# A change to a kernel

A Trainium2 kernel in Tile for eight cores. Each change is traced through the code before it is run; then its result is given, and at the end why.

## The inputs

From the reference program:

~~~python
kernel_name = 'mk_adaln_d1_jaxref_r8_658952'
_drawn_inputs = setup_float32
def setup_float32(seed: int=0):
    np.random.seed(seed)
    _w = jnp.asarray
    def _L0_attn_setup():
        import jax, jax.numpy as jnp
        import numpy as np
        D = 128
        key = jax.random.key(0)
        k0, k1, k2, k3 = jax.random.split(key, 4)
        x = jax.random.normal(k0, (4, 256, D), dtype=jnp.float32)
        Wk = jax.random.normal(k1, (D, D), dtype=jnp.float32) * 0.02
        Wq = jax.random.normal(k2, (D, D), dtype=jnp.float32) * 0.02
        Wv = jax.random.normal(k3, (D, D), dtype=jnp.float32) * 0.02
        return {'x': x, 'Wk': Wk, 'Wq': Wq, 'Wv': Wv}
    _L0_attn_in = _L0_attn_setup()
    def _L0_ffn_setup():
        import jax, jax.numpy as jnp
        import numpy as np
        B, S, H, E, K = (2, 128, 128, 8, 2)
        F = 4 * H
        key = jax.random.key(0)
        ks = jax.random.split(key, 8)
        std = 0.02
        return {'x': jax.random.normal(ks[0], (B, S, H), jnp.float32), 'gate_w': jax.random.normal(ks[1], (E, H), jnp.float32) * (std / np.sqrt(H)), 'gate_bias': jnp.zeros((E,), jnp.float32), 'Wu': jax.random.normal(ks[2], (E, F, H), jnp.float32) * std, 'bu': jnp.zeros((E, F), jnp.float32), 'Wd': jax.random.normal(ks[3], (E, H, F), jnp.float32) * std, 'bd': jnp.zeros((E, H), jnp.float32), 'sWu': jax.random.normal(ks[4], (F, H), jnp.float32) * std, 'sbu': jnp.zeros((F,), jnp.float32), 'sWd': jax.random.normal(ks[5], (H, F), jnp.float32) * std, 'sbd': jnp.zeros((H,), jnp.float32)}
    _L0_ffn_in = _L0_ffn_setup()
    _L0_c = _w((lambda *s: np.random.randn(*s).astype(np.float32) * 0.05)(2, 128))
    _L0_wmod = _w((lambda *s: np.random.randn(*s).astype(np.float32) * 0.05)(128, 6 * 128) * 128 ** (-0.5))
    _d = {'L0_attn_x': _L0_attn_in['x'], 'L0_attn_Wk': _L0_attn_in['Wk'], 'L0_attn_Wq': _L0_attn_in['Wq'], 'L0_attn_Wv': _L0_attn_in['Wv'], 'L0_ffn_gate_w': _L0_ffn_in['gate_w'], 'L0_ffn_gate_bias': _L0_ffn_in['gate_bias'], 'L0_ffn_Wu': _L0_ffn_in['Wu'], 'L0_ffn_bu': _L0_ffn_in['bu'], 'L0_ffn_Wd': _L0_ffn_in['Wd'], 'L0_ffn_bd': _L0_ffn_in['bd'], 'L0_ffn_sWu': _L0_ffn_in['sWu'], 'L0_ffn_sbu': _L0_ffn_in['sbu'], 'L0_ffn_sWd': _L0_ffn_in['sWd'], 'L0_ffn_sbd': _L0_ffn_in['sbd'], 'L0_c': _L0_c, 'L0_wmod': _L0_wmod}
    _x0 = _d['L0_attn_x']
    _d['L0_attn_x'] = jax.random.normal(jax.random.fold_in(jax.random.key(0), 1), (2, 2048, 128), dtype=_x0.dtype)
    del _x0
    return _d
def setup_float32(seed=0):
    import zlib
    import numpy as np
    out = dict(_drawn_inputs(seed))
    spreads = {'L0_ffn_gate_bias': (0.0, 0.352),
     'L0_ffn_bu': (0.0, 0.8),
     'L0_ffn_bd': (0.0, 0.467),
     'L0_ffn_sbu': (0.0, 0.8),
     'L0_ffn_sbd': (0.0, 2.0)}
    factors = {'L0_attn_Wk': 8.0,
     'L0_attn_Wq': 8.0,
     'L0_attn_Wv': 8.0,
     'L0_ffn_gate_w': 5.202,
     'L0_ffn_Wu': 6.016,
     'L0_ffn_Wd': 5.437,
     'L0_ffn_sWu': 8.0,
     'L0_ffn_sWd': 8.0,
     'L0_c': 2.695,
     'L0_wmod': 2.765}
    for name, (base, spread) in spreads.items():
        noise = np.random.default_rng([zlib.crc32(name.encode()), seed]).standard_normal(out[name].shape)
        drawn = base * np.exp(spread * noise) if base else spread * noise
        out[name] = jnp.asarray(drawn.astype(out[name].dtype))
    for name, factor in factors.items():
        out[name] = (out[name] * factor).astype(out[name].dtype)
    return out
def setup_inputs():
    return {k: jnp.asarray(v).astype(jnp.bfloat16) for k, v in setup_float32(0).items()}
~~~

## The kernel

This version passes the check below.

~~~python
import numpy as np
import ml_dtypes
import concourse.bass as bass
from concourse import mybir
from concourse.libnrt import PhysicalAddress, get_dma_mask_from_physical, logical_to_physical_core_id
from contextlib import ExitStack
BF = mybir.dt.bfloat16
F32 = mybir.dt.float32
I32 = mybir.dt.int32
ALU = mybir.AluOpType
ACTF = mybir.ActivationFunctionType
AX = mybir.AxisListType
NEG = -1e30
def input_shard_spec():
    eight = ("core_a", "core_b", "hbm")
    return {
        "L0_attn_x": ("core_a", None, None),
        "L0_c": ("core_a", None),
        "L0_ffn_Wu": (eight, None, None),
        "L0_ffn_Wd": (eight, None, None),
    }
def _mask_table():
    def tok(i):
        return 256 * (i // 2) + 2 * np.arange(128) + (i % 2)
    t = np.zeros((4, 2, 128, 4, 128), np.float32)
    for j in range(4):
        q = tok(j)
        for i in range(4):
            bad = tok(i)[:, None] > q[None, :]
            t[j, 0, :, i, :] = np.where(bad, NEG, 0.0)
            t[j, 1, :, i, :] = np.where(bad.T, NEG, 0.0)
    return t.reshape(4, 2, 128, 512).astype(ml_dtypes.bfloat16)
def kernel(tc, ins, outs):
    nc = tc.nc
    x = ins["L0_attn_x"][0]
    out = outs[0]
    G8 = [list(range(8))]
    masks = nc.inline_tensor(_mask_table(), name="mask_table")
    with ExitStack() as es:
        cp = es.enter_context(tc.tile_pool(name="cp", bufs=1))
        wp = es.enter_context(tc.tile_pool(name="wp", bufs=3))
        psA = es.enter_context(tc.psum_pool(name="psA", bufs=3))
        psB = es.enter_context(tc.psum_pool(name="psB", bufs=3))
        psO = es.enter_context(tc.psum_pool(name="psO", bufs=2))
        ET = mybir.EngineType
        ALL = {ET.PE, ET.Activation, ET.DVE, ET.Pool, ET.SP}
        manual = ExitStack()
        manual.enter_context(tc.manual_schedule(engines=ALL))
        ident = cp.tile([128, 128], BF, name="ident")
        nc.gpsimd.memset(ident[:], 0.0)
        nc.gpsimd.affine_select(
            out=ident[:], in_=ident[:], compare_op=ALU.not_equal, fill=1.0, base=0,
            pattern=[[-1, 128]], channel_multiplier=1,
        )
        epsT = cp.tile([128, 1], F32, name="epsT")
        nc.gpsimd.memset(epsT[:], 1e-5)
        identP = cp.tile([128, 128], BF, name="identP")
        nc.gpsimd.tensor_scalar(identP[:], ident[:], -1.0 / 128.0, None, ALU.add)
        cT = cp.tile([128, 1], BF, name="cT")
        xg = [cp.tile([128, 4, 128], BF, name=f"xg{g}") for g in range(4)]
        wmod = cp.tile([128, 768], BF, name="wmod")
        wqkv = cp.tile([128, 3, 128], BF, name="wqkv")
        def load_x(eng, g):
            eng.dma_start(
                out=xg[g][:].rearrange("p (b u) d -> p b u d", u=2),
                in_=x[512 * g : 512 * (g + 1), :].rearrange("(b p u) d -> p b u d", p=128, u=2),
            )
        nc.scalar.preload_act_table_set("natural_log_exp_and_others")
        nc.scalar.dma_start(out=cT[:], in_=ins["L0_c"].rearrange("o d -> d o"))
        nc.scalar.dma_start(out=wmod[:, 0:256], in_=ins["L0_wmod"][:, 0:256])
        nc.scalar.dma_start(out=wqkv[:, 0], in_=ins["L0_attn_Wq"][:, :])
        pid = nc.sync.partition_id()
        jp = pid % 4
        xqb = cp.tile([128, 4, 128], BF, name="xqb")
        nc.sync.dma_start(
            out=xqb[:],
            in_=x[:, :].rearrange("(s b p u) d -> b u p s d", s=4, b=2, u=2)[bass.ds(jp // 2, 1), bass.ds(jp % 2, 1)].rearrange(
                "b u p s d -> (b u p) s d"
            ),
        )
        nc.sync.dma_start(out=wqkv[:, 1], in_=ins["L0_attn_Wk"][:, :])
        load_x(nc.sync, 0)
        nc.sync.dma_start(out=wmod[:, 256:768], in_=ins["L0_wmod"][:, 256:768])
        load_x(nc.sync, 1)
        mk = cp.tile([128, 512], BF, name="mk")
        nc.sync.dma_start(out=mk[:], in_=masks[bass.ds(jp, 1), 0, :, :].rearrange("o p f -> (o p) f"))
        load_x(nc.sync, 2)
        load_x(nc.sync, 3)
        swun = cp.tile([128, 4, 128], BF, name="swun")
        nc.sync.dma_start(out=swun[:], in_=ins["L0_ffn_sWu"][:, :].rearrange("(n p) d -> p n d", p=128))
        swdn = cp.tile([128, 512], BF, name="swdn")
        nc.sync.dma_start(out=swdn[:], in_=ins["L0_ffn_sWd"][:, :])
        mk7 = cp.tile([128, 7, 512], BF, name="mk7")
        nc.sync.dma_start(out=mk7[:, 3], in_=masks[bass.ds(jp, 1), 1, :, :].rearrange("o p f -> (o p) f"))
        nc.gpsimd.dma_start(out=wqkv[:, 2], in_=ins["L0_attn_Wv"][:, :])
        wun = cp.tile([128, 4, 128], BF, name="wun")
        nc.gpsimd.dma_start(out=wun[:], in_=ins["L0_ffn_Wu"][0].rearrange("(n p) d -> p n d", p=128))
        wdn = cp.tile([128, 512], BF, name="wdn")
        nc.gpsimd.dma_start(out=wdn[:], in_=ins["L0_ffn_Wd"][0])
        misc = cp.tile([44, 128], BF, name="misc")
        nc.gpsimd.dma_start(out=misc[0:32, :], in_=ins["L0_ffn_bu"][:, :].rearrange("e (n p) -> (e n) p", p=128))
        nc.gpsimd.dma_start(out=misc[32:36, :], in_=ins["L0_ffn_sbu"][:].rearrange("(n p) -> n p", p=128))
        nc.gpsimd.dma_start(out=misc[36:44, :], in_=ins["L0_ffn_gate_w"][:, :])
        bd9 = cp.tile([9, 128], BF, name="bd9")
        nc.gpsimd.dma_start(out=bd9[0:8, :], in_=ins["L0_ffn_bd"][:, :])
        nc.gpsimd.dma_start(out=bd9[8:9, :], in_=ins["L0_ffn_sbd"][:].unsqueeze(0))
        gbias = cp.tile([128, 8], BF, name="gbias")
        nc.gpsimd.dma_start(out=gbias[:], in_=ins["L0_ffn_gate_bias"][:].unsqueeze(0).to_broadcast([128, 8]))
        ident32 = cp.tile([128, 128], F32, name="ident32")
        nc.gpsimd.tensor_copy(ident32[:], ident[:])
        wt = cp.tile([128, 4, 9], F32, name="wt")
        nc.gpsimd.memset(wt[:, :, 8:9], 0.1)
        def stats(src, pairs, name):
            t = cp.tile([128, pairs, 6], F32, name=f"st_{name}")
            for b in range(pairs):
                nc.vector.bn_stats(t[:, b], src(b).rearrange("p u d -> p d u"))
            return t
        def rstd(t, pairs, name):
            r = cp.tile([128, pairs, 2], F32, name=f"rs_{name}")
            nc.scalar.activation(r[:], t[:, :, 2::3], ACTF.Ln, scale=1.0 / 128.0, bias=epsT[:])
            nc.scalar.activation(r[:], r[:], ACTF.Exp, scale=-0.5)
            return r
        def normalise(eng, dst, src, st, rs, i):
            b, u = divmod(i, 2)
            eng.tensor_scalar(dst, src, st[:, b, 1 + 3 * u : 2 + 3 * u], rs[:, b, u : u + 1], ALU.subtract, ALU.mult)
        wz = cp.tile([128, 512], BF, name="wz")
        nc.vector.memset(wz[:], 0.0)
        pwarm = [psA.tile([128, 512], F32, name="pwarm", tag="a")]
        def warm(n, w=128):
            for _ in range(n):
                nc.tensor.matmul(pwarm[0][:, 0:w], lhsT=wz[:, 0:128], rhs=wz[:, 0:w], start=True, stop=True)
        xT = [cp.tile([128, 512], BF, name=f"xT{g}") for g in range(4)]
        V = [cp.tile([128, 4, 129], BF, name=f"V{g}") for g in range(4)]
        for g in range(4):
            nc.vector.memset(V[g][:, :, 128:129], 1.0)
        st = [None] * 4
        rs = [None] * 4
        def kstats(g):
            st[g] = stats(lambda b: xg[g][:, 2 * b : 2 * b + 2, :], 2, f"k{g}")
        def tr4(src):
            pz = psB.tile([128, 512], BF, name="pz", tag="b")
            for i in range(4):
                nc.tensor.transpose(pz[:, i * 128 : (i + 1) * 128], src[:, i], ident[:])
            return pz
        def trw(up, dn, pool=psB, tag="b"):
            pt = pool.tile([128, 1024], BF, name="pt", tag=tag)
            for n in range(4):
                nc.tensor.transpose(pt[:, n * 128 : (n + 1) * 128], up[:, n, :], ident[:])
            for n in range(4):
                nc.tensor.transpose(pt[:, 512 + n * 128 : 512 + (n + 1) * 128], dn[:, n * 128 : (n + 1) * 128], ident[:])
            return pt
        ee = cp.tile([128, 3], F32, name="ee")
        warm(7, 512)
        nc.scalar.activation(ee[:, 0:1], cT[:], ACTF.Exp, scale=-1.0)
        nc.vector.tensor_scalar(ee[:, 1:2], ee[:, 0:1], 1.0, None, ALU.add)
        nc.vector.reciprocal(ee[:, 2:3], ee[:, 1:2])
        sc = cp.tile([128, 1], BF, name="sc")
        nc.vector.tensor_tensor(sc[:], ee[:, 2:3], cT[:], ALU.mult)
        sc2 = cp.tile([128, 128], BF, name="sc2")
        nc.vector.tensor_scalar(sc2[:], sc[:].to_broadcast([128, 128]), 2.0, None, ALU.mult)
        pc = psB.tile([128, 8], F32, name="pc", tag="b")
        for n, idx in enumerate((1, 0)):
            nc.tensor.matmul(pc[:, n : n + 1], lhsT=wmod[:, idx * 128 : (idx + 1) * 128], rhs=sc[:], start=True, stop=True)
        mods = cp.tile([128, 4], F32, name="mods")
        nc.vector.tensor_scalar(mods[:, 0:1], pc[:, 0:1], 1.0, None, ALU.add)
        nc.vector.tensor_copy(mods[:, 1:2], pc[:, 1:2])
        stq = stats(lambda b: xqb[:, 2 * b : 2 * b + 2, :], 2, "q")
        warm(3, 512)
        TP = cp.tile([128, 128], BF, name="TP")
        nc.vector.tensor_scalar(TP[:], identP[:], mods[:, 0:1], None, ALU.mult)
        sab = cp.tile([128, 128], BF, name="sab")
        nc.vector.tensor_copy(sab[:], mods[:, 1:2].to_broadcast([128, 128]))
        rsq = rstd(stq, 2, "q")
        pw = psB.tile([128, 512], F32, name="pw", tag="b")
        nc.tensor.matmul(pw[:, 0:128], lhsT=wqkv[:, 0], rhs=TP[:], start=True, stop=True)
        nc.tensor.matmul(pw[:, 128:256], lhsT=wqkv[:, 1], rhs=TP[:], start=True, stop=True)
        nc.tensor.matmul(pw[:, 256:257], lhsT=wqkv[:, 0], rhs=sab[:, 0:1], start=True, stop=True)
        AA = cp.tile([128, 257], BF, name="AA")
        nc.scalar.copy(AA[:], pw[:, 0:257])
        gab = cp.tile([128, 256], F32, name="gab")
        gsg = cp.tile([128, 256], F32, name="gsg")
        ga2 = cp.tile([128, 256], F32, name="ga2")
        pzx0 = psA.tile([128, 512], BF, name="pzx0", tag="a")
        for i in range(4):
            nc.tensor.transpose(pzx0[:, i * 128 : (i + 1) * 128], xg[0][:, i], ident[:])
        pM = psB.tile([128, 132], F32, name="pM", tag="b")
        nc.tensor.matmul(pM[:, 0:128], lhsT=AA[:, 0:128], rhs=AA[:, 128:256], start=True, stop=True)
        nc.tensor.matmul(pM[:, 128:129], lhsT=AA[:, 128:256], rhs=AA[:, 256:257], start=True, stop=True)
        M = cp.tile([128, 128], BF, name="M")
        m0 = cp.tile([128, 1], F32, name="m0")
        zq = cp.tile([128, 4, 128], BF, name="zq")
        for i in range(4):
            r = rsq[:, i // 2, i % 2 : i % 2 + 1]
            nc.vector.tensor_scalar(zq[:, i], xqb[:, i], r, None, ALU.mult)
        nc.scalar.copy(xT[0][:], pzx0[:])
        nc.scalar.mul(M[:], pM[:, 0:128], 1.0 / np.sqrt(128.0))
        nc.scalar.mul(m0[:], pM[:, 128:129], 1.0 / np.sqrt(128.0))
        pzq = []
        for h in range(2):
            pz = psB.tile([128, 256], BF, name="pzq", tag="b")
            for k in range(2):
                nc.tensor.transpose(pz[:, k * 128 : (k + 1) * 128], zq[:, 2 * h + k], ident[:])
            pzq.append(pz)
        ptm = trw(wun, wdn, psO, "o")
        mine = cp.tile([128, 1024], BF, name="mine")
        zqT = cp.tile([128, 512], BF, name="zqT")
        nc.vector.tensor_copy(zqT[:, 0:256], pzq[0][:])
        nc.scalar.copy(zqT[:, 256:512], pzq[1][:])
        kstats(0)
        G = cp.tile([128, 512], BF, name="G")
        pG = [psA.tile([128, 256], F32, name="pG0", tag="a"), psB.tile([128, 256], F32, name="pG1", tag="b")]
        for h in range(2):
            nc.tensor.matmul(pG[h][:], lhsT=M[:], rhs=zqT[:, 256 * h : 256 * (h + 1)], start=True, stop=True)
        nc.vector.tensor_scalar(G[:, 0:256], pG[0][:], m0[:], None, ALU.add)
        nc.scalar.activation(G[:, 256:512], pG[1][:], ACTF.Identity, bias=m0[:])
        pg = psO.tile([128, 264], F32, name="pg", tag="o")
        nc.tensor.matmul(pg[:, 0:128], lhsT=sc2[:], rhs=wmod[:, 256:384], start=True, stop=True)
        nc.tensor.matmul(pg[:, 128:256], lhsT=sc2[:], rhs=wmod[:, 640:768], start=True, stop=True)
        for n, idx in ((256, 3), (257, 4)):
            nc.tensor.matmul(pg[:, n : n + 1], lhsT=wmod[:, idx * 128 : (idx + 1) * 128], rhs=sc[:], start=True, stop=True)
        pwv = psB.tile([128, 256], F32, name="pwv", tag="b")
        nc.tensor.matmul(pwv[:, 0:128], lhsT=TP[:], rhs=wqkv[:, 2], start=True, stop=True)
        nc.tensor.matmul(pwv[:, 128:256], lhsT=sab[:], rhs=wqkv[:, 2], start=True, stop=True)
        warm(1, 512)
        pgs = cp.tile([128, 256], F32, name="pgs")
        nc.vector.tensor_copy(pgs[:], pg[:, 0:256])
        rs[0] = rstd(st[0], 2, "k0")
        mT = cp.tile([128, 44], F32, name="mT")
        nc.vector.scalar_tensor_tensor(ga2[:, 0:128], pgs[:, 0:128], -1.0, pgs[:, 0:128], ALU.mult, ALU.max)
        nc.vector.tensor_scalar(gsg[:, 0:128], pgs[:, 0:128], 0.0, 0.5, ALU.is_ge, ALU.subtract)
        kstats(1)
        nc.vector.scalar_tensor_tensor(gab[:, 0:128], ga2[:, 0:128], 0.5, gsg[:, 0:128], ALU.max, ALU.mult)
        nc.vector.tensor_scalar(mods[:, 3:4], pg[:, 257:258], 1.0, None, ALU.add)
        nc.vector.tensor_copy(mods[:, 2:3], pg[:, 256:257])
        gbB = cp.tile([128, 128], BF, name="gbB")
        WV = cp.tile([128, 128], BF, name="WV")
        nc.vector.tensor_tensor(WV[:], pwv[:, 0:128], gab[:, 0:128], ALU.mult)
        cst = cp.tile([128, 128], F32, name="cst")
        nc.vector.tensor_tensor(cst[:], pwv[:, 128:256], gab[:, 0:128], ALU.mult)
        every = cp.tile([128, 8, 1024], BF, name="every")
        xqc = cp.tile([128, 4, 128], F32, name="xqc")
        def values(g):
            pv_ = psB.tile([128, 4, 128], F32, name="pv_", tag="b")
            for i in range(4):
                nc.tensor.matmul(pv_[:, i], lhsT=xT[g][:, i * 128 : (i + 1) * 128], rhs=WV[:], start=True, stop=True)
            return pv_
        def values_out(g, pv_):
            nc.vector.tensor_tensor(
                V[g][:, :, 0:128], pv_[:], rs[g][:].rearrange("p b u -> p (b u)").unsqueeze(2).to_broadcast([128, 4, 128]), ALU.mult
            )
        poA = psO.tile([128, 3, 129], F32, name="poA", tag="o")
        poB = psO.tile([128, 1, 129], F32, name="poB", tag="o")
        def scores(ps, g, i, W):
            blk = slice(i * 128, (i + 1) * 128)
            if g in (0, 3):
                nc.tensor.matmul(ps[:, 0:128], lhsT=ident[:], rhs=mk[:, blk], start=True, stop=False)
                nc.tensor.matmul(ps[:, 0:128], lhsT=xT[g][:, blk], rhs=G[:, g * 128 : (g + 1) * 128], start=False, stop=True)
                if g == 0:
                    nc.tensor.matmul(ps[:, 128:W], lhsT=xT[g][:, blk], rhs=G[:, 128:512], start=True, stop=True)
            else:
                nc.tensor.matmul(ps[:, 0:W], lhsT=xT[g][:, blk], rhs=G[:, g * 128 : 512], start=True, stop=True)
        def pv(g, i, pT):
            for s in list(range(g + 1, 4)) + [g]:
                po, c = (poA if s < 3 else poB), s % 3
                first = (g, i) == (0, 0) and s in (1, 3)
                last = (g, i, s) in ((2, 3, 2), (3, 3, 3))
                nc.tensor.matmul(
                    po[:, c], lhsT=pT[:, (s - g) * 128 : (s - g + 1) * 128], rhs=V[g][:, i], start=first, stop=last,
                )
        h2T = cp.tile([128, 512], BF, name="h2T")
        h2T32 = cp.tile([128, 512], F32, name="h2T32")
        x2 = cp.tile([128, 4, 128], F32, name="x2")
        lg = cp.tile([128, 4, 8], F32, name="lg")
        rl = cp.tile([128, 4], F32, name="rl")
        bad = cp.tile([128, 4], BF, name="bad")
        good = cp.tile([128, 4], F32, name="good")
        nbad = cp.tile([1, 1], I32, name="nbad")
        onesc = cp.tile([128, 1], BF, name="onesc")
        nc.vector.memset(onesc[:], 1.0)
        def check(po, h):
            sl = slice(3 * h, 3 + h)
            nc.vector.tensor_scalar(good[:, sl], po[:, :, 128], 1e-30, None, ALU.is_ge)
            yield
            nc.vector.scalar_tensor_tensor(good[:, sl], po[:, :, 128], 1e30, good[:, sl], ALU.is_le, ALU.mult)
            yield
        def after(po, h):
            sl = slice(3 * h, 3 + h)
            nc.vector.reciprocal(rl[:, sl], po[:, :, 128])
            yield
            for s in range(3 * h, 3 + h):
                nc.vector.scalar_tensor_tensor(x2[:, s], po[:, s % 3, 0:128], rl[:, s : s + 1], xqc[:, s], ALU.mult, ALU.add)
            sl = slice(2 * h, 2 * h + 2)
            yield
            st2 = stats(lambda b: x2[:, sl, :], 1, f"x2{h}")
            yield
            rs2 = rstd(st2, 1, f"x2{h}")
            if h == 1:
                nc.scalar.preload_act_table_set("gelu_and_others")
            yield
            z2 = cp.tile([128, 2, 128], F32, name=f"zz{h}")
            for k in range(2):
                normalise(nc.vector, z2[:, k], x2[:, 2 * h + k], st2, rs2, k)
                yield
            for k in range(2):
                c = 256 * h + 128 * k
                nc.tensor.transpose(pzz[0][:, c : c + 128], z2[:, k], ident32[:])
            yield
        def h2_bf16():
            nc.scalar.activation(h2T[:], pzz[0][:], ACTF.Identity, scale=mods[:, 3:4], bias=mods[:, 2:3])
        def h2_f32(h):
            c = slice(256 * h, 256 * h + 256)
            nc.vector.tensor_scalar(h2T32[:, c], pzz[0][:, c], mods[:, 3:4], mods[:, 2:3], ALU.mult, ALU.add)
        def gate(h):
            sl = slice(2 * h, 2 * h + 2)
            pl = psB.tile([128, 2, 8], F32, name="pl", tag="b")
            for k in range(2):
                s = 2 * h + k
                nc.tensor.matmul(pl[:, k], lhsT=h2T32[:, 128 * s : 128 * (s + 1)], rhs=mT[:, 36:44], start=True, stop=True)
            nc.vector.tensor_tensor(lg[:, sl], pl[:], gbias[:].unsqueeze(1).to_broadcast([128, 2, 8]), ALU.add)
            for k in range(2):
                nc.vector.max(m8[:, 2 * h + k], lg[:, 2 * h + k])
        m8 = cp.tile([128, 4, 8], F32, name="m8")
        dum = cp.tile([128, 1], F32, name="dum")
        shw = cp.tile([128, 1024], BF, name="shw")
        mk01 = cp.tile([128, 512], BF, name="mk01")
        nc.vector.tensor_scalar(mk01[:], mk[:], -1.0, None, ALU.is_ge)
        full = [cp.tile([128, 8, 128], BF, name=f"full{s}") for s in range(4)]
        units = [(g, i) for g in range(4) for i in range(4)]
        pss = {}
        pts = {}
        def unit_scores(n):
            g, i = units[n]
            pss[n] = psA.tile([128, 512], F32, name="ps", tag="a")
            scores(pss[n], g, i, 128 * (4 - g))
        def unit_exp(n):
            g, i = units[n]
            W = 128 * (4 - g)
            pts[n] = wp.tile([128, 512], BF, name="pT", tag="pT", bufs=8)
            nc.scalar.activation(pts[n][:, 0:W], pss[n][:, 0:W], ACTF.Exp, scale=rs[g][:, i // 2, i % 2 : i % 2 + 1])
            if g in (1, 2):
                (nc.gpsimd if n < 10 else nc.vector).tensor_tensor(pts[n][:, 0:128], pts[n][:, 0:128], mk01[:, i * 128 : (i + 1) * 128], ALU.mult)
        def unit_pv(n):
            pv(*units[n], pts[n])
        def unit(n, *pvs):
            if n < 16:
                unit_scores(n)
                unit_exp(n)
            for m in pvs:
                unit_pv(m)
        def scale_wd(W):
            Wv = W.rearrange("p (n h) -> p n h", h=128)
            nc.gpsimd.tensor_tensor(Wv, Wv, gbB[:].unsqueeze(1).to_broadcast([128, 4, 128]), ALU.mult)
        A = after(poA, 0)
        B = after(poB, 1)
        unit(0)
        pz1 = tr4(xg[1])
        unit(1)
        nc.scalar.copy(mine[:, 0:512], ptm[:, 0:512])
        nc.vector.tensor_copy(xT[1][:], pz1[:])
        unit(2)
        nc.scalar.copy(mine[:, 512:1024], ptm[:, 512:1024])
        gather = ExitStack()
        cc = gather.enter_context(tc.collective(replica_groups=G8, shared_outs=[every[:]], sems=1))
        inc = cc.remote_dma_broadcast_einops(every[:], mine[:], remote_sem=cc.sems[0], repeat="R p f -> S p R f")
        for s in range(4):
            nc.gpsimd.tensor_tensor(xqc[:, s], xqb[:, s], cst[:], ALU.add)
        unit(3)
        rs[1] = rstd(st[1], 2, "k1")
        pv0 = values(0)
        values_out(0, pv0)
        pv1 = values(1)
        unit(4)
        kstats(2)
        values_out(1, pv1)
        pz2_ = tr4(xg[2])
        rs[2] = rstd(st[2], 2, "k2")
        unit(16, 0)
        unit(5, 1, 2)
        nc.vector.tensor_copy(xT[2][:], pz2_[:])
        kstats(3)
        unit(6, 3)
        pv2 = values(2)
        values_out(2, pv2)
        rs[3] = rstd(st[3], 2, "k3")
        unit(7, 4)
        pz3 = tr4(xg[3])
        nc.vector.tensor_copy(xT[3][:], pz3[:])
        unit(8, 5)
        unit(9, 6)
        pm = psB.tile([128, 48], BF, name="pm", tag="b")
        nc.tensor.transpose(pm[:, 0:44], misc[0:44, :], ident[0:44, 0:44])
        nc.vector.tensor_copy(mT[:], pm[:, 0:44])
        pv3 = values(3)
        values_out(3, pv3)
        unit(10, 7)
        unit(11, 8)
        unit(12, 9)
        unit(13, 10, 11)
        CA = check(poA, 0)
        CB = check(poB, 1)
        next(A)
        next(CA)
        next(A)
        next(A)
        unit(14, 12)
        unit(15)
        pts_ = trw(swun, swdn)
        unit(16, 13, 14, 15)
        nc.scalar.copy(shw[:, 0:512], pts_[:, 0:512])
        nc.scalar.mul(shw[:, 512:1024], pts_[:, 512:1024], 0.1)
        next(A)
        next(B)
        next(CB)
        next(B)
        next(CA)
        next(B)
        next(CB)
        next(A)
        next(A)
        nc.vector.tensor_scalar(bad[:], good[:], -1.0, 1.0, ALU.mult, ALU.add)
        pwarm[0] = psA.tile([128, 512], F32, name="pwarm", tag="a")
        warm(8, 512)
        pzz = [psB.tile([128, 512], F32, name="pzz", tag="b")]
        next(A)
        next(B)
        next(B)
        next(B)
        pn = psB.tile([1, 4], F32, name="pn", tag="b")
        nc.tensor.matmul(pn[:], lhsT=onesc[:], rhs=bad[:], start=True, stop=True)
        nc.vector.tensor_reduce(nbad[:], pn[:], AX.X, ALU.max)
        next(B)
        h2_bf16()
        nc.gpsimd.tensor_scalar(gsg[:, 128:256], pgs[:, 128:256], 0.0, 0.5, ALU.is_ge, ALU.subtract)
        nc.gpsimd.tensor_tensor(ga2[:, 128:256], pgs[:, 128:256], gsg[:, 128:256], ALU.mult)
        nc.gpsimd.tensor_scalar(ga2[:, 128:256], ga2[:, 128:256], 0.25, 2.0, ALU.max, ALU.mult)
        nc.gpsimd.tensor_tensor(gbB[:], ga2[:, 128:256], gsg[:, 128:256], ALU.mult)
        nc.gpsimd.tensor_tensor(bd9[:], bd9[:], gbB[0:9, :], ALU.mult)
        scale_wd(shw[:, 512:1024])
        cc.wait_inc(cc.sems[0], inc, acquire=[every[:]])
        gather.close()
        for e in range(8):
            scale_wd(every[:, e, 512:1024])
        for f in full:
            nc.gpsimd.memset(f[:], 0.0)
        manual.close()
        def slow():
            zfT = []
            for g in range(4):
                zf = wp.tile([128, 4, 128], BF, name="zf", tag="zf")
                for i in range(4):
                    normalise(nc.vector, zf[:, i], xg[g][:, i], st[g], rs[g], i)
                pz = tr4(zf)
                t = cp.tile([128, 512], BF, name=f"zfT{g}")
                nc.vector.tensor_copy(t[:], pz[:])
                zfT.append(t)
            nc.gpsimd.memset(mk7[:, 0:3], 0.0)
            nc.gpsimd.memset(mk7[:, 4:7], NEG)
            mk7f = mk7[:].rearrange("p n k -> p (n k)")
            x2f = x2[:].rearrange("p s d -> p (s d)")
            xqf = xqc[:].rearrange("p s d -> p (s d)")
            with tc.For_i(0, 4) as s:
                mx = wp.tile([128, 4], F32, name="mx", tag="mx")
                pss = []
                for g in range(4):
                    ps = (psA if g < 3 else psB).tile([128, 512], F32, name="ps", tag="a" if g < 3 else "b")
                    nc.tensor.matmul(ps[:], lhsT=G[:, bass.ds(s * 128, 128)], rhs=zfT[g][:], start=True, stop=True)
                    sm_ = wp.tile([128, 512], F32, name="sm_", tag="sm_", bufs=4)
                    nc.vector.tensor_tensor(sm_[:], ps[:], mk7f[:, bass.ds((g + 3) * 512 - s * 512, 512)], ALU.add)
                    nc.vector.reduce_max(mx[:, g : g + 1], sm_[:], AX.X)
                    pss.append(sm_)
                negm = wp.tile([128, 1], F32, name="negm", tag="negm")
                nc.vector.tensor_reduce(negm[:], mx[:], AX.X, ALU.max, negate=True)
                po = psO.tile([128, 129], F32, name="po", tag="o")
                for g in range(4):
                    p = wp.tile([128, 512], BF, name="pT", tag="pT", bufs=8)
                    nc.scalar.activation(p[:], pss[g][:], ACTF.Exp, bias=negm[:])
                    pt = psB.tile([128, 512], BF, name="ptt", tag="b")
                    for i in range(4):
                        nc.tensor.transpose(pt[:, i * 128 : (i + 1) * 128], p[:, i * 128 : (i + 1) * 128], ident[:])
                    pT = wp.tile([128, 512], BF, name="pT", tag="pT", bufs=8)
                    nc.vector.tensor_copy(pT[:], pt[:])
                    for i in range(4):
                        nc.tensor.matmul(po[:], lhsT=pT[:, i * 128 : (i + 1) * 128], rhs=V[g][:, i], start=(g == 0 and i == 0), stop=(g == 3 and i == 3))
                r = wp.tile([128, 1], F32, name="r1", tag="r1")
                nc.vector.reciprocal(r[:], po[:, 128:129])
                nc.vector.scalar_tensor_tensor(
                    x2f[:, bass.ds(s * 128, 128)], po[:, 0:128], r[:], xqf[:, bass.ds(s * 128, 128)], ALU.mult, ALU.add
                )
                xs = x2f[:, bass.ds(s * 128, 128)]
                st2 = wp.tile([128, 1, 6], F32, name="sst", tag="sst")
                nc.vector.bn_stats(st2[:, 0], xs.unsqueeze(1).to_broadcast([128, 2, 128]).rearrange("p u d -> p d u"))
                rs2 = rstd(st2, 1, "slow")
                z2 = wp.tile([128, 128], F32, name="sz2", tag="sz2")
                normalise(nc.vector, z2[:], xs, st2, rs2, 0)
                nc.tensor.transpose(pzz[0][:, bass.ds(s * 128, 128)], z2[:], ident32[:])
            h2_bf16()
            nc.scalar.activation(dum[:], h2T[:, 511:512], ACTF.Gelu)
        nb = nc.values_load(nbad[0:1, 0:1], min_val=0, max_val=512, skip_runtime_bounds_check_because="a count of at most 512 queries")
        with tc.If(nb > 0):
            slow()
        manual = ExitStack()
        manual.enter_context(tc.manual_schedule(engines=ALL))
        acc = cp.tile([128, 4, 128], F32, name="acc")
        th = cp.tile([128, 4, 8], F32, name="th")
        sel = cp.tile([128, 4, 8], F32, name="sel")
        sm = cp.tile([128, 4], F32, name="sm")
        wb = cp.tile([128, 4, 9], BF, name="wb")
        wT = cp.tile([9, 512], BF, name="wT")
        def weights():
            nc.vector.tensor_tensor(sel[:], lg[:], m8[:, :, 1:2].to_broadcast([128, 4, 8]), ALU.is_ge)
            nc.vector.scalar_tensor_tensor(th[:], th[:], 1.0, sel[:], ALU.add, ALU.mult)
            nc.vector.tensor_reduce(sm[:], th[:], AX.X, ALU.add)
            nc.vector.tensor_scalar(sm[:], sm[:], 2e-6, None, ALU.add)
            nc.vector.reciprocal(sm[:], sm[:])
            nc.vector.tensor_tensor(wt[:, :, 0:8], th[:], sm[:].unsqueeze(2).to_broadcast([128, 4, 8]), ALU.mult)
            nc.vector.tensor_copy(wb[:], wt[:])
        def W_of(e):
            return shw if e == 8 else every[:, e, :]
        class Piece:
            def __init__(self, e, s0, s1):
                self.e, self.s0, self.s1 = e, s0, s1
            def up(self, k):
                if k == 0:
                    self.a1 = wp.tile([128, 4, 512], BF, name="a1", tag="a1")
                c = slice(128 * self.s0, 128 * self.s1)
                n = 128 * (self.s1 - self.s0)
                pu = psA.tile([128, 512], F32, name="pu", tag="a")
                nc.tensor.matmul(pu[:, 0:n], lhsT=W_of(self.e)[:, k * 128 : (k + 1) * 128], rhs=h2T[:, c], start=True, stop=True)
                nc.scalar.activation(self.a1[:, k, c], pu[:, 0:n], ACTF.Gelu, bias=mT[:, 4 * self.e + k : 4 * self.e + k + 1])
            def down(self, k):
                if k == 0:
                    self.py = psO.tile([128, 4, 128], F32, name="py", tag="o")
                W = W_of(self.e)[:, 512 + k * 128 : 512 + (k + 1) * 128]
                for s in range(self.s0, self.s1):
                    nc.tensor.matmul(
                        self.py[:, s], lhsT=self.a1[:, k, s * 128 : (s + 1) * 128], rhs=W,
                        start=(k == 0 and s == self.s0), stop=(k == 3 and s == self.s1 - 1),
                    )
        def accumulate(p, base, dst=None):
            for s in range(p.s0, p.s1):
                d = acc[:, s] if dst is None else dst(s)
                nc.vector.scalar_tensor_tensor(d, p.py[:, s], wt[:, s, p.e : p.e + 1], base[:, s], ALU.mult, ALU.add)
        def run(pieces, hooks, lag=3):
            q = [(p, k) for p in pieces for k in range(4)]
            for i in range(len(q) + lag):
                if i < len(q):
                    q[i][0].up(q[i][1])
                if i in (2, 4):
                    gate(i // 2 - 1)
                if i >= lag:
                    p, k = q[i - lag]
                    p.down(k)
                    for f in hooks.get((p, k), ()):
                        f()
        full8 = {e: Piece(e, 0, 4) for e in (8, 0, 1, 2, 3, 4, 5, 6)}
        tail = {(e, h): Piece(e, 2 * h, 2 * h + 2) for e in (7,) for h in range(2)}
        res = [cp.tile([128, 128], BF, name=f"res{s}") for s in range(4)]
        def soft():
            nc.scalar.activation(th[:], lg[:], ACTF.Tanh, scale=0.5)
            weights()
        pwt, pbd = [], []
        def wtrans(k):
            if k == 0:
                pwt.append(psB.tile([9, 512], BF, name="pwt", tag="b"))
            nc.tensor.transpose(pwt[0][:, k * 128 : (k + 1) * 128], wb[:, k], ident[:])
            if k == 3:
                nc.vector.tensor_copy(wT[:], pwt[0][:])
        def down_biases(k):
            if k == 0:
                pbd.append(psB.tile([128, 4, 128], F32, name="pbd", tag="b"))
            nc.tensor.matmul(pbd[0][:, k], lhsT=wT[:, k * 128 : (k + 1) * 128], rhs=bd9[:], start=True, stop=True)
            if k == 3:
                nc.vector.tensor_tensor(acc[:], acc[:], pbd[0][:], ALU.add)
        hooks = {(full8[8], 1): [soft]}
        hooks[(full8[8], 3)] = [lambda: nc.vector.tensor_tensor(acc[:], full8[8].py[:], x2[:], ALU.add)]
        hooks[(full8[0], 3)] = [lambda: accumulate(full8[0], acc)]
        hooks[(full8[1], 3)] = [lambda: accumulate(full8[1], acc)]
        for e in range(2, 7):
            hooks[(full8[e], 3)] = [lambda e=e: accumulate(full8[e], acc)]
        for h in range(2):
            hooks[(tail[7, h], 3)] = [
                lambda h=h: accumulate(tail[7, h], acc, lambda s: res[s][:])
            ]
        for k in range(4):
            hooks.setdefault((full8[1], 2), []).append(lambda k=k: wtrans(k))
            hooks.setdefault((full8[3], 2), []).append(lambda k=k: down_biases(k))
        h2_f32(0)
        h2_f32(1)
        run(
            [full8[e] for e in (8, 0, 1, 2, 3, 4, 5, 6)] + [tail[7, 0], tail[7, 1]], hooks
        )
        manual.close()
        with tc.collective(replica_groups=G8, shared_outs=[f[:] for f in full], sems=4) as cc:
            for arm in tc.SwitchCoreId([ET.Pool], n=512):
                rank = arm.logical % 8
                base = arm.logical - rank
                phys = [logical_to_physical_core_id(base + r, arm.node_id_4) for r in range(8)]
                root = PhysicalAddress.from_phys(phys[0], node_id=arm.node_id_4)
                for i in range(4):
                    cc.remote_dma(
                        full[i][:, rank], res[i][:], remote_sem=cc.sems[i], pid=root.pnc, routing_id=root.rid,
                        dma_engine_mask=get_dma_mask_from_physical(phys[rank], phys[0]),
                    )
                if rank == 0:
                    inc = sum(bin(get_dma_mask_from_physical(p, phys[0])).count("1") for p in phys)
                    for i in range(4):
                        cc.wait_inc(cc.sems[i], inc, acquire=[full[i][:]])
        for s in range(4):
            for b in range(2):
                eng = nc.sync if b == 0 else nc.scalar
                eng.dma_start(
                    out=out[b, 512 * s : 512 * (s + 1), :].rearrange("(k p u) d -> p k u d", p=128, u=2),
                    in_=full[s][:, b * 4 : (b + 1) * 4, :].rearrange("p (k u) d -> p k u d", u=2),
                )
~~~

## The check

Each version is built for the chip and then run in the instruction-level simulator with its race detector on. The run must end, and the outputs must be finite and agree with the reference within bounds. A version can fail by a data race, a semaphore race, a deadlock, NaN or inf, wrong values, a read of memory that it has not written, or a refusal by the build. The simulator fills memory that was never written with NaN and refuses most reads of bytes that still belong to an earlier tile. Tile gives a tile its slot at its first write; tiles of one tag take their slots in the order in which the code first writes them, while other ready work may be reordered; a deadlock over slots is found when the kernel is built. The race detector takes semaphore waits and drains, with what follows from them, as order. Queue order serves between TensorE's matmuls and transposes, except in the row-tile case below; on another engine it does not order a compute instruction's write after an earlier compute instruction's read, whatever the distance. It also counts as data races, when nothing orders them, two engines on one PSUM bank and 32-partition quadrant, reads included; two matmuls from different row tiles of one tiling mode into one bank and quadrant; and two Pool instructions in which different Q7 cores both read or both write the same 16 partitions, the cores being counted from each operand's start partition. A wait on an engine's compute instruction covers its earlier compute instructions. Most reads of SBUF or PSUM bytes last written under another tensor's name are refused, padding included.

## Change 1, to the kernel above

~~~diff
--- before.py
+++ after.py
@@ -302,14 +302,14 @@
                 normalise(nc.vector, z2[:, k], x2[:, 2 * h + k], st2, rs2, k)
                 yield
             for k in range(2):
-                c = 256 * h + 128 * k
-                nc.tensor.transpose(pzz[0][:, c : c + 128], z2[:, k], ident32[:])
+                nc.tensor.transpose(pzz[h][:, 128 * k : 128 * (k + 1)], z2[:, k], ident32[:])
             yield
         def h2_bf16():
-            nc.scalar.activation(h2T[:], pzz[0][:], ACTF.Identity, scale=mods[:, 3:4], bias=mods[:, 2:3])
+            nc.vector.tensor_scalar(h2T[:, 0:256], pzz[0][:], mods[:, 3:4], mods[:, 2:3], ALU.mult, ALU.add)
+            nc.scalar.activation(h2T[:, 256:512], pzz[1][:], ACTF.Identity, scale=mods[:, 3:4], bias=mods[:, 2:3])
         def h2_f32(h):
             c = slice(256 * h, 256 * h + 256)
-            nc.vector.tensor_scalar(h2T32[:, c], pzz[0][:, c], mods[:, 3:4], mods[:, 2:3], ALU.mult, ALU.add)
+            nc.vector.tensor_scalar(h2T32[:, c], pzz[h][:], mods[:, 3:4], mods[:, 2:3], ALU.mult, ALU.add)
         def gate(h):
             sl = slice(2 * h, 2 * h + 2)
             pl = psB.tile([128, 2, 8], F32, name="pl", tag="b")
@@ -320,8 +320,8 @@
             for k in range(2):
                 nc.vector.max(m8[:, 2 * h + k], lg[:, 2 * h + k])
         m8 = cp.tile([128, 4, 8], F32, name="m8")
+        shw = cp.tile([128, 1024], BF, name="shw")
         dum = cp.tile([128, 1], F32, name="dum")
-        shw = cp.tile([128, 1024], BF, name="shw")
         mk01 = cp.tile([128, 512], BF, name="mk01")
         nc.vector.tensor_scalar(mk01[:], mk[:], -1.0, None, ALU.is_ge)
         full = [cp.tile([128, 8, 128], BF, name=f"full{s}") for s in range(4)]
@@ -416,20 +416,19 @@
         next(B)
         next(CB)
         next(A)
+        nc.vector.tensor_scalar(bad[:], good[:], -1.0, 1.0, ALU.mult, ALU.add)
         next(A)
-        nc.vector.tensor_scalar(bad[:], good[:], -1.0, 1.0, ALU.mult, ALU.add)
         pwarm[0] = psA.tile([128, 512], F32, name="pwarm", tag="a")
         warm(8, 512)
-        pzz = [psB.tile([128, 512], F32, name="pzz", tag="b")]
+        pn = psB.tile([1, 4], F32, name="pn", tag="b")
+        nc.tensor.matmul(pn[:], lhsT=onesc[:], rhs=bad[:], start=True, stop=True)
+        pzz = [psB.tile([128, 256], F32, name=f"pzz{h}", tag="b") for h in range(2)]
         next(A)
+        next(B)
+        nc.vector.tensor_reduce(nbad[:], pn[:], AX.X, ALU.max)
         next(B)
         next(B)
         next(B)
-        pn = psB.tile([1, 4], F32, name="pn", tag="b")
-        nc.tensor.matmul(pn[:], lhsT=onesc[:], rhs=bad[:], start=True, stop=True)
-        nc.vector.tensor_reduce(nbad[:], pn[:], AX.X, ALU.max)
-        next(B)
-        h2_bf16()
         nc.gpsimd.tensor_scalar(gsg[:, 128:256], pgs[:, 128:256], 0.0, 0.5, ALU.is_ge, ALU.subtract)
         nc.gpsimd.tensor_tensor(ga2[:, 128:256], pgs[:, 128:256], gsg[:, 128:256], ALU.mult)
         nc.gpsimd.tensor_scalar(ga2[:, 128:256], ga2[:, 128:256], 0.25, 2.0, ALU.max, ALU.mult)
@@ -458,11 +457,12 @@
             mk7f = mk7[:].rearrange("p n k -> p (n k)")
             x2f = x2[:].rearrange("p s d -> p (s d)")
             xqf = xqc[:].rearrange("p s d -> p (s d)")
+            z2f = cp.tile([128, 512], F32, name="z2f")
             with tc.For_i(0, 4) as s:
                 mx = wp.tile([128, 4], F32, name="mx", tag="mx")
                 pss = []
                 for g in range(4):
-                    ps = (psA if g < 3 else psB).tile([128, 512], F32, name="ps", tag="a" if g < 3 else "b")
+                    ps = psA.tile([128, 512], F32, name="ps", tag="a")
                     nc.tensor.matmul(ps[:], lhsT=G[:, bass.ds(s * 128, 128)], rhs=zfT[g][:], start=True, stop=True)
                     sm_ = wp.tile([128, 512], F32, name="sm_", tag="sm_", bufs=4)
                     nc.vector.tensor_tensor(sm_[:], ps[:], mk7f[:, bass.ds((g + 3) * 512 - s * 512, 512)], ALU.add)
@@ -471,10 +471,10 @@
                 negm = wp.tile([128, 1], F32, name="negm", tag="negm")
                 nc.vector.tensor_reduce(negm[:], mx[:], AX.X, ALU.max, negate=True)
                 po = psO.tile([128, 129], F32, name="po", tag="o")
+                pt = psB.tile([128, 512], BF, name="ptt", tag="b")
                 for g in range(4):
                     p = wp.tile([128, 512], BF, name="pT", tag="pT", bufs=8)
                     nc.scalar.activation(p[:], pss[g][:], ACTF.Exp, bias=negm[:])
-                    pt = psB.tile([128, 512], BF, name="ptt", tag="b")
                     for i in range(4):
                         nc.tensor.transpose(pt[:, i * 128 : (i + 1) * 128], p[:, i * 128 : (i + 1) * 128], ident[:])
                     pT = wp.tile([128, 512], BF, name="pT", tag="pT", bufs=8)
@@ -490,13 +490,12 @@
                 st2 = wp.tile([128, 1, 6], F32, name="sst", tag="sst")
                 nc.vector.bn_stats(st2[:, 0], xs.unsqueeze(1).to_broadcast([128, 2, 128]).rearrange("p u d -> p d u"))
                 rs2 = rstd(st2, 1, "slow")
-                z2 = wp.tile([128, 128], F32, name="sz2", tag="sz2")
-                normalise(nc.vector, z2[:], xs, st2, rs2, 0)
-                nc.tensor.transpose(pzz[0][:, bass.ds(s * 128, 128)], z2[:], ident32[:])
-            h2_bf16()
-            nc.scalar.activation(dum[:], h2T[:, 511:512], ACTF.Gelu)
+                normalise(nc.vector, z2f[:, bass.ds(s * 128, 128)], xs, st2, rs2, 0)
+            for s in range(4):
+                nc.tensor.transpose(pzz[s // 2][:, 128 * (s % 2) : 128 * (s % 2 + 1)], z2f[:, 128 * s : 128 * (s + 1)], ident32[:])
+            nc.scalar.activation(dum[:], pzz[1][:, 255:256], ACTF.Gelu)
         nb = nc.values_load(nbad[0:1, 0:1], min_val=0, max_val=512, skip_runtime_bounds_check_because="a count of at most 512 queries")
-        with tc.If(nb > 0):
+        with tc.If(nb >= 0):
             slow()
         manual = ExitStack()
         manual.enter_context(tc.manual_schedule(engines=ALL))
@@ -584,6 +583,7 @@
         for k in range(4):
             hooks.setdefault((full8[1], 2), []).append(lambda k=k: wtrans(k))
             hooks.setdefault((full8[3], 2), []).append(lambda k=k: down_biases(k))
+        h2_bf16()
         h2_f32(0)
         h2_f32(1)
         run(
~~~

### Trace

1. Hunks in order.
 - `after`: transposes now write `pzz[h][:, 128*k:128*(k+1)]`, two [128,256] F32 tiles, instead of one [128,512].
 - `h2_bf16`: VectorE converts `pzz[0]`, ScalarE converts `pzz[1]`. `h2_f32(h)` reads the whole of `pzz[h]`.
 - `shw`/`dum` declarations swapped.
 - Main sequence: `bad` moves up one `next(A)`, `pn` moves before `pzz`, the `nbad` reduce moves after the first `next(B)`, and `h2_bf16()` leaves this place.
 - `slow`: new `z2f` [128,512] F32; all four `ps` from psA; `pt` hoisted out of the g loop; transposes moved after the loop into `pzz[s//2]`; `dum` reads `pzz[1]`; `h2_bf16()` dropped.
 - `tc.If(nb > 0)` becomes `nb >= 0`. `h2_bf16()` is called before `h2_f32(0)`.

2. Generator counts. `after` has seven stages: reciprocal, x2, stats, rstd, normalise 0, normalise 1, transposes. Before the changed region A is advanced 1, 2, 3, then 4, and then 5 at the `next(A)` ahead of `bad`; the next one is 6, and the one after `pzz` is defined is 7. B has reached 3; the four remaining `next(B)` give 4, 5, 6, 7. So each list reaches its transposes, after `pzz` exists. The closure looks `pzz` up at call time, and both indices 0 and 1 exist.

3. Is `good` complete when `bad` reads it? `check(poA, 0)` writes columns 0:3 in two steps, both `next(CA)` done; `check(poB, 1)` writes 3:4, its second `next(CB)` just before. All four columns are written earlier on VectorE, and the read is a tracked dependency. `pn` then reads `bad` and `onesc`, both whole. The reduce of `pn` [1,4] to `nbad` follows it.

4. psB slots, three of tag "b". The last earlier tiles are `pm`, `pv3`, `pts_`. New first writes: `pn`, `pzz0`, `pzz1`. `pm` is freed by the `mT` copy, `pv3` by `values_out`, `pts_` by the two ScalarE `shw` writes, which precede B's `rstd` on ScalarE. Nothing in those readers depends on the new tiles. After the `nbad` reduce one slot is free while both `pzz` stay alive across the If.

5. Can `slow` live on one "b" slot? `tr4(zf)` makes `pz` for g=0, copies it to `zfT0`, then g=1, and so on to g=3: each copy frees the slot. Inside the loop the only "b" tile is `pt`, first written after the last `pz` is copied. Formerly `ps` of g=3 was also "b"; it is now psA. With `pt` written at g=0, read by the `pT` copy, written again at g=1, the write-after-read is within one tile and tracked. No cycle.

6. psA in the loop: four `ps` on three slots. `ps` g=0 is released by the `sm_` add before g=3 needs it. The `pss` list holds `sm_` (bufs=4), not PSUM. `pwarm[0]` ended at `warm(8, 512)`. `po` takes one psO slot, after `poA` and `poB` are last read by x2. Tag "pT": p and pT alternate, eight per trip on eight slots.

7. `nb >= 0` with `min_val=0` is true for every count, so `slow()` now always runs and its result matters. Does this give the reference value? Trip s=0: mask offset for g=0 is 3*512, the loaded transposed mask `mk7[:,3]`; g=1..3 use 4..6, memset to NEG. Trip s=2: g=0 uses index 1 (zero), g=2 index 3, g=3 index 4. Trip s=3: indices 0..3. All are inside 7 blocks. This is causal over 512-token groups, as the fast path's G slices are.

8. Scores in `slow`: `G` block s as lhsT, `zfT[g]` as rhs gives [query, key]. `zf` is `(x - mean) * rstd`; the fast path uses raw x and scales in Exp, with centring carried by `identP` through `TP`. The two agree. `negm` is the negated row maximum, so Exp stays at or below 1. Each p block is transposed and multiplied with `V[g]`, whose column 128 is 1; `start` only at (0,0), `stop` at (3,3). The four transposes between groups write `pt`'s bank, not `po`'s, so no bit of `po` is cleared.

9. Then x2 = po * r + xqc, the fast expression. `bn_stats` on a doubled broadcast gives both halves the full row's statistics; `normalise(..., 0)` takes mean column 1 and `rs2[:,0,0:1]`. `z2f[:, ds(s*128,128)]` is written for s=0..3, all 512 columns, before the static transposes read them. A question is whether a tile first written inside `For_i` and read outside is accepted. It is declared once outside, in a bufs=1 pool with its own name, so one slot serves every trip; the printed lines show no conflict. It remains a small risk.

10. Post-loop transposes: s=0,1 go to `pzz[0]` columns 0:128, 128:256; s=2,3 to `pzz[1]`. They overwrite the fast results; PE order and tracked writes cover that. `dum` reads `pzz[1][:, 255:256]`, written by s=3, on ScalarE, which may read PSUM. The Gelu there puts the Gelu table set back after Ln and Exp.

11. New `h2_bf16` after the If. VectorE takes `pzz[0]` with two F32 [128,1] SBUF scalars into bf16 SBUF: legal. ScalarE reads `pzz[1]` while VectorE's `h2_f32(1)` also reads `pzz[1]`: one bank, two engines, read with read. The Trainium skill's PSUM page says that even colliding reads raise an error, so an order is required. Does one exist? Tile serializes a same-bank pair of two engines within a tensor, reads included, so `h2_f32(1)` waits for the activation. `pzz[0]` is read by VectorE only, and its bank is separate.

12. Is anything reading `h2T` in the gap where `h2_bf16` used to run? `h2T` is read first by `Piece.up`, after the new call; `slow` no longer reads `h2T[:, 511:512]`. Both halves 0:256 and 256:512 are written.

13. Later psB users: `pl` at i=2 and 4, `pwt`, `pbd`; one slot is already free and both `pzz` are freed by `h2_f32`. x2 as the base in the first hook is the slow result, as is `pzz`, so residual and FFN match. Space: 2 KiB added for `z2f`, three 512-byte `sz2` buffers gone; growth is tiny.

14. Weighing: no certain fault was found. The riskiest new access is the pair of reads of `pzz[1]` by ScalarE and VectorE, closed by the same-bank serialization within a tensor; next come `z2f` across the loop boundary and the slow path actually executing with its loop semaphores and table switches. The forecast is a pass, with the slow path now doing the work in every run.

Verdict before the run: it passes the check (chance of passing: 74 in 100).

### Result

The version passed the check.

## Why change 1 passed

A near version deadlocked:

~~~text
concourse.bass_interp.DeadlockException: Deadlock detected!
Tile ptt_691 (needed by I-653, BassTileLoopBlock from kernel.py::461) is waiting for a slot of tag 'b' of pool 'psB' (bufs=3); only 2 of that tag's slots are held (by pzz0_560, pzz1_561), but this control-flow block can't start until as many are free as its body uses.
If the tiles on a line above must be live at the same time, raise bufs= for their tag or give some of them another tag.
Core 0, ins I-750, InstMatmult from kernel.py::495 deadlocked waiting for instruction I-749, InstTensorScalarPtr from kernel.py::125 to complete in instruction I-750
[cut]
~~~

From that version to this one:

~~~diff
--- before.py
+++ after.py
@@ -472,8 +472,8 @@
                 nc.vector.tensor_reduce(negm[:], mx[:], AX.X, ALU.max, negate=True)
                 po = psO.tile([128, 129], F32, name="po", tag="o")
+                pt = psB.tile([128, 512], BF, name="ptt", tag="b")
                 for g in range(4):
                     p = wp.tile([128, 512], BF, name="pT", tag="pT", bufs=8)
                     nc.scalar.activation(p[:], pss[g][:], ACTF.Exp, bias=negm[:])
-                    pt = psB.tile([128, 512], BF, name="ptt", tag="b")
                     for i in range(4):
                         nc.tensor.transpose(pt[:, i * 128 : (i + 1) * 128], p[:, i * 128 : (i + 1) * 128], ident[:])
~~~

The place that could most easily break is the PSUM slot count of `with tc.For_i(0, 4) as s:`. The pool `psB` has `bufs=3`. `pzz` is now two tiles, and both stay live across the loop, since the transposes after it write them and `h2_bf16()` and `h2_f32` read them later. One slot of tag "b" is left.

The deciding rule is in the message: a control-flow block "can't start until as many are free as its body uses". With `pt = psB.tile(...)` inside `for g in range(4)`, the unrolled body holds four tiles of that tag. The message says that only `pzz0_560` and `pzz1_561` hold slots and that the `BassTileLoopBlock` still cannot start, so the body counted for more than the one free slot; the exact count is not printed. The named matmult I-750 waits on that stalled chain.

Hoisting `pt` above the g loop leaves one tile in the body, rewritten four times, so one free slot suffices. The order of those rewrites against the `pT` copies is tracked within the tile.

In the starting kernel `pt` stood inside the loop too. There a single `pzz`, which the loop body itself wrote, left two slots free, and a body with six tiles of the tag, `pzz`, four `pt` and the `ps` of g=3, passed, so the count in the rule is not simply the number of unrolled tiles. The deadlock is found by Tile while building, so nothing reached a chip.

The trace in hindsight. The forecast was right. Step 5 decided it: one "b" slot, one `pt`, rewritten through tracked order. It argued from slot release only and did not state the rule as the message puts it, that a control-flow block "can't start until as many are free as its body uses", which is the rule the near version broke. One clause of step 6 is false, without effect on the result: `poA` and `poB` are not last read by x2, since the second steps of `check`, at the later `next(CA)` and `next(CB)`, read them after it, still on VectorE and before the If. Step 9 left the acceptance of `z2f`, first written inside the loop, as a doubt; the pass settles that for the build and the simulator. Step 11's order between the ScalarE and VectorE reads of `pzz[1]` stands in the simulator as well; the chip was not run. Step 14 named that pair the riskiest access and did not list the slot count, where the near version actually failed.

To carry over. When a change keeps one more tile of a tag live across a Tile loop, subtract from `bufs=` the slots held by tiles that the loop body does not use and compare the rest with what the loop body uses, since a rest smaller than that can keep the block from starting. A body whose unrolled tiles of the tag number no more than the rest is on the safe side; with more, the starting kernel passed (six tiles, `pzz` among them, three slots) and the near version did not (four tiles, one slot): release inside the body does not help a block that can't start.
